# Start-up schedule of the MoE stage: normalisation tile split, in-place residual add, and the ordering of the first experts, shared-expert units and routing products

A Trainium2 kernel in raw Bass, reviewed for correctness before it was run.

## The reference

~~~python
import numpy as np
import jax
import jax.numpy as jnp
def _softmax(x, axis=-1):
    return jax.nn.softmax(x, axis=axis)
def _gelu(x):
    return jax.nn.gelu(x, approximate=True)
def _silu(x):
    return jax.nn.silu(x)
def _sigmoid(x):
    return jax.nn.sigmoid(x)
def _layernorm(x, axis=-1, eps=1e-05):
    m = jnp.mean(x, axis=axis, keepdims=True)
    v = jnp.var(x, axis=axis, keepdims=True)
    return (x - m) / jnp.sqrt(v + eps)
def _scatter_add(tgt, idx, src, axis=0):
    return tgt.at[idx].add(src)
def _segment_sum(src, seg, n):
    return jax.ops.segment_sum(src, seg, n)
kernel_name = 'mk_gnn_ffn_d1_gnn_r16_01e7d6'
def setup_inputs(seed: int=0):
    np.random.seed(seed)
    _w = jnp.asarray
    def _rec_inputs():
        import jax
        import jax.numpy as jnp
        _gk = jax.random.key(seed)
        x = -0.0002117 + 1 * jax.random.normal(jax.random.fold_in(_gk, 1), (625, 512), jnp.float32)
        _s = jax.random.randint(jax.random.fold_in(_gk, 2), (5000,), 0, 625, jnp.int32)
        _d = jax.random.randint(jax.random.fold_in(_gk, 3), (5000,), 0, 625, jnp.int32)
        _loop = jnp.arange(625, dtype=jnp.int32)
        src = jnp.concatenate([_s, _d, _loop])
        dst = jnp.concatenate([_d, _s, _loop])
        _o = jnp.argsort(dst, stable=True)
        src = src[_o]
        dst = dst[_o]
        return (x, src, dst)
    x, src, dst = _rec_inputs()
    def _L0_gnn_setup():
        import jax, jax.numpy as jnp
        import numpy as np
        BN_EPS = 1e-05
        def batch_norm(h, gamma, beta):
            mu = jnp.mean(h, axis=0)
            var = jnp.var(h, axis=0)
            return (h - mu) * jax.lax.rsqrt(var + BN_EPS) * gamma + beta
        key = jax.random.key(seed)
        ks = jax.random.split(key, 6)
        N, E, dim = (3125, 100000, 512)
        hidden = dim * 2
        x = jax.random.normal(ks[0], (N, dim), dtype=jnp.float32)
        edge_index = jax.random.randint(ks[1], (2, E), 0, N, dtype=jnp.int64)
        s1 = 1.0 / np.sqrt(dim)
        s2 = 1.0 / np.sqrt(hidden)
        return {'x': x, 'edge_index': edge_index, 'eps': jnp.float32(0.0), 'W1': jax.random.uniform(ks[2], (dim, hidden), jnp.float32, -s1, s1), 'b1': jnp.zeros((hidden,), jnp.float32), 'g1': jnp.ones((hidden,), jnp.float32), 'be1': jnp.zeros((hidden,), jnp.float32), 'W2': jax.random.uniform(ks[3], (hidden, dim), jnp.float32, -s2, s2), 'b2': jnp.zeros((dim,), jnp.float32), 'g2': jnp.ones((dim,), jnp.float32), 'be2': jnp.zeros((dim,), jnp.float32)}
    _L0_gnn_all = _L0_gnn_setup()
    _L0_gnn_in = {k: v for k, v in _L0_gnn_all.items() if k in ('eps', 'W1', 'b1', 'g1', 'be1', 'W2', 'b2', 'g2', 'be2')}
    del _L0_gnn_all
    def _L0_ffn_setup():
        import jax, jax.numpy as jnp
        import numpy as np
        E = 64
        K = 6
        NS = 2
        D = 512
        F = 512
        def _swiglu_ffn(x, wg, wu, wd):
            return jax.nn.silu(x @ wg) * (x @ wu) @ wd
        key = jax.random.key(seed)
        ks = jax.random.split(key, 8)
        s = 0.02
        return {'hidden_states': jax.random.normal(ks[0], (2, 1024, D), dtype=jnp.float32), 'Wr': jax.random.normal(ks[1], (D, E), dtype=jnp.float32) * s, 'sWg': jax.random.normal(ks[2], (NS, D, F), dtype=jnp.float32) * s, 'sWu': jax.random.normal(ks[3], (NS, D, F), dtype=jnp.float32) * s, 'sWd': jax.random.normal(ks[4], (NS, F, D), dtype=jnp.float32) * s, 'Wg': jax.random.normal(ks[5], (E, D, F), dtype=jnp.float32) * s, 'Wu': jax.random.normal(ks[6], (E, D, F), dtype=jnp.float32) * s, 'Wd': jax.random.normal(ks[7], (E, F, D), dtype=jnp.float32) * s}
    _L0_ffn_all = _L0_ffn_setup()
    _L0_ffn_in = {k: v for k, v in _L0_ffn_all.items() if k in ('Wr', 'sWg', 'sWu', 'sWd', 'Wg', 'Wu', 'Wd')}
    del _L0_ffn_all
    return {'x': x, 'src': src, 'dst': dst, 'L0_gnn_eps': _L0_gnn_in['eps'], 'L0_gnn_W1': _L0_gnn_in['W1'], 'L0_gnn_b1': _L0_gnn_in['b1'], 'L0_gnn_g1': _L0_gnn_in['g1'], 'L0_gnn_be1': _L0_gnn_in['be1'], 'L0_gnn_W2': _L0_gnn_in['W2'], 'L0_gnn_b2': _L0_gnn_in['b2'], 'L0_gnn_g2': _L0_gnn_in['g2'], 'L0_gnn_be2': _L0_gnn_in['be2'], 'L0_ffn_Wr': _L0_ffn_in['Wr'], 'L0_ffn_sWg': _L0_ffn_in['sWg'], 'L0_ffn_sWu': _L0_ffn_in['sWu'], 'L0_ffn_sWd': _L0_ffn_in['sWd'], 'L0_ffn_Wg': _L0_ffn_in['Wg'], 'L0_ffn_Wu': _L0_ffn_in['Wu'], 'L0_ffn_Wd': _L0_ffn_in['Wd']}
def reference(x, src, dst, L0_gnn_eps, L0_gnn_W1, L0_gnn_b1, L0_gnn_g1, L0_gnn_be1, L0_gnn_W2, L0_gnn_b2, L0_gnn_g2, L0_gnn_be2, L0_ffn_Wr, L0_ffn_sWg, L0_ffn_sWu, L0_ffn_sWd, L0_ffn_Wg, L0_ffn_Wu, L0_ffn_Wd):
    import jax
    import jax.numpy as jnp
    def _L0_gnn_ref(x, edge_index, eps, W1, b1, g1, be1, W2, b2, g2, be2):
        import jax, jax.numpy as jnp
        import numpy as np
        BN_EPS = 1e-05
        def batch_norm(h, gamma, beta):
            mu = jnp.mean(h, axis=0)
            var = jnp.var(h, axis=0)
            return (h - mu) * jax.lax.rsqrt(var + BN_EPS) * gamma + beta
        N = x.shape[0]
        src, dst = (edge_index[0], edge_index[1])
        agg = jax.ops.segment_sum(x[src], dst, num_segments=N)
        h = (1.0 + eps) * x + agg
        h = jax.nn.relu(batch_norm(h @ W1 + b1, g1, be1))
        h = h @ W2 + b2
        h = jax.nn.relu(batch_norm(h, g2, be2))
        return x + h
    def _L0_ffn_ref(hidden_states, Wr, sWg, sWu, sWd, Wg, Wu, Wd):
        import jax, jax.numpy as jnp
        import numpy as np
        E = 64
        K = 6
        NS = 2
        D = 512
        F = 512
        def _swiglu_ffn(x, wg, wu, wd):
            return jax.nn.silu(x @ wg) * (x @ wu) @ wd
        B, S, d = hidden_states.shape
        x = hidden_states.reshape(-1, d)
        N = x.shape[0]
        shared = jnp.zeros_like(x)
        for e in range(NS):
            shared = shared + _swiglu_ffn(x, sWg[e], sWu[e], sWd[e])
        logits = x @ Wr
        probs = jax.nn.softmax(logits, axis=-1)
        top_w, top_i = jax.lax.top_k(probs, K)
        top_w = top_w / jnp.sum(top_w, axis=-1, keepdims=True)
        gate = jnp.zeros((N, E), dtype=x.dtype).at[jnp.arange(N)[:, None], top_i].set(top_w)
        routed = jnp.zeros_like(x)
        for e in range(E):
            routed = routed + _swiglu_ffn(x, Wg[e], Wu[e], Wd[e]) * gate[:, e:e + 1]
        out = (shared + routed + x).reshape(B, S, d)
        return out
    edge_index = jnp.stack([src, dst])
    x = x + _L0_gnn_ref(_layernorm(x, axis=-1), edge_index, L0_gnn_eps, L0_gnn_W1, L0_gnn_b1, L0_gnn_g1, L0_gnn_be1, L0_gnn_W2, L0_gnn_b2, L0_gnn_g2, L0_gnn_be2)
    x = x + _L0_ffn_ref(_layernorm(x, axis=-1)[None], L0_ffn_Wr, L0_ffn_sWg, L0_ffn_sWu, L0_ffn_sWd, L0_ffn_Wg, L0_ffn_Wu, L0_ffn_Wd)[0]
    return x
_drawn_inputs = setup_inputs
def setup_inputs(seed=0):
    import zlib
    import numpy as np
    out = dict(_drawn_inputs(seed))
    spreads = {'L0_gnn_b1': (0.0, 2.0),
     'L0_gnn_g1': (1.0, 0.2),
     'L0_gnn_be1': (0.0, 0.294),
     'L0_gnn_b2': (0.0, 2.0),
     'L0_gnn_g2': (1.0, 0.2),
     'L0_gnn_be2': (0.0, 0.1)}
    factors = {'L0_ffn_Wr': 8.0,
     'L0_ffn_Wg': 8.0,
     'L0_ffn_Wu': 8.0,
     'L0_ffn_Wd': 8.0,
     'L0_ffn_sWg': 8.0,
     'L0_ffn_sWu': 8.0,
     'L0_ffn_sWd': 8.0}
    for name, (base, spread) in spreads.items():
        noise = np.random.default_rng([zlib.crc32(name.encode()), seed]).standard_normal(out[name].shape)
        drawn = base * np.exp(spread * noise) if base else spread * noise
        out[name] = jnp.asarray(drawn.astype(out[name].dtype))
    for name, factor in factors.items():
        out[name] = (out[name] * factor).astype(out[name].dtype)
    return out
~~~

## The kernel before

This version passed the check below.

Parts that the change does not touch are left out, as marked.

~~~python
import concourse.bass as bass
from concourse import mybir
from contextlib import ExitStack
f32 = mybir.dt.float32
f32r = mybir.dt.float32r
bf16 = mybir.dt.bfloat16
i16 = mybir.dt.int16
i32 = mybir.dt.int32
u32 = mybir.dt.uint32
ALU = mybir.AluOpType
ACT = mybir.ActivationFunctionType
AX = mybir.AxisListType
def gnn_moe_kernel(nc, x_in, src_in, dst_in, eps_in, W1, b1, g1, be1, W2, b2, g2, be2,
                   Wr, sWg, sWu, sWd, Wg, Wu, Wd, out):
    N, D = x_in.shape
    NE = src_in.shape[0]
    H = W1.shape[1]
    E = Wg.shape[0]
    NS = sWg.shape[0]
    TOPK = 6
    EPS = 1e-5
    P = 125
    T = N // P
    C = NE // P
    assert N == T * P and NE == C * P and D == 512 and H == 2 * D and E == 64
    KD = D // 128
    KH = H // 128
    EVEN = P // 16 * 16
    PARTS = ((0, EVEN), (EVEN, P))
    G = 25
    NG = N // G
    GB = P // G
    U = 5
    NV = NG * U
    NSM = 8
    XROUNDS = -(-C // U) - 1
    HALF = 313
    NP = 2 * HALF
    PART = (HALF, N - HALF)
    BIG, SMALL = 64, 32
    CAP = BIG + SMALL
    AW = D // 2
    HW = AW + D // 4
    MAXOV = 64
    FAR = 1000.0
    NR = 13
    NX = 3
    AHEAD = 3
    FIXED = 6
    NBIG = 22
    ROW_STEPS = [(0, CAP), (12, 80), (NBIG, BIG), (32, 60), (44, 56), (54, 52)]
    LAST = 1
    RANK = (list(range(FIXED)) + list(range(NBIG, E - LAST)) + list(range(FIXED, NBIG)) + list(range(E - LAST, E)))
    ROWS = [[r for a, r in ROW_STEPS if a <= rank][-1] for rank in RANK]
    CAPS = [CAP if rank < NBIG else BIG for rank in RANK]
    BASE_AFTER = 58
    NY = 3
    NEAR = 50
    NREP = 10
    PRE = 3 * 16
    NGU = 2 * KD
    NPIECE = NGU + T
    ctx = ExitStack()
    with ctx:
        base = [-(-nc.sbuf_base // 64) * 64]
        def region(size):
            at = base[0]
            base[0] = at + -(-size // 64) * 64
            assert base[0] <= nc.sbuf_usable_end, base[0]
            return at
        class Region:
            def __init__(self, size):
                self.start, self.end = region(size), 0
# ... lines 74 to 102 left out
        eps1 = m("eps1", [P, 1], f32)
        pidx = m("pidx", [128, 1], f32)
        cmin = m("cmin", [C, 1], f32)
        cmax = m("cmax", [C, 1], f32)
        grp_lo = m("grp_lo", [C, NG], f32)
        grp_hi = m("grp_hi", [C, NG], f32)
        touchf = m("touchf", [C, NG], f32)
        touch = m("touch", [C, NG], bf16)
        rank = m("rank", [C, NG], f32)
        iota_u = m("iota_u", [C, U], f32)
        grp_of = m("grp_of", [P, NV], f32)
        iota_s = m("iota_s", [P, P], i16)
        steps = m("steps", [1, XROUNDS], f32)
        more = m("more", [1, XROUNDS], f32)
        most = m("most", [1, 2], f32)
        rounds_i = m("rounds_i", [1, 1], i32)
        negm = m("negm", [P, T], f32)
        st6 = m("st6", [128, T, 6], f32)
        mv = m("mv", [128, T, 2], f32)
        veps = m("veps", [128, T], f32)
        vroot = m("vroot", [128, T], f32)
        rstd = m("rstd", [128, T], f32)
        vtmp = m("vtmp", [128, T], f32)
        marks = m("marks", [1, T + 2], f32)
        bscale = m("bscale", [128, KH + KD], f32)
        bshift = m("bshift", [128, KH + KD], f32)
        ovrow = m("ovrow", [1, 2 * MAXOV + 1], i32)
        order = m("order", [1, E], i32)
        lidx = m("lidx", [BIG, 1], i32)
        lgate = m("lgate", [128, 1], f32)
        lsv = m("lsv", [P, T], f32)
        lgid = m("lgid", [P, T, 5], bf16)
        gsel = [m(f"gsel{i}", [P, T, 5], bf16) for i in range(2)]
        ntok = m("ntok", [P, T], f32)
        wr_f = m("wr_f", [128, KD, E], f32)
        cntL = m("cntL", [E, 128], f32)
        numL = m("numL", [E, 128], f32)
        iotaAB = m("iotaAB", [128, 2, 128], f32)
        x_sb = rX.place("x_sb", [P, T, D], f32)
        h0 = rH0.place("h0", [P, T, D], f32)
        rH0.rewind()
        xn = rH0.place("xn", [P, T, D], f32)
        rH0.rewind()
        ring_x = rH0.place("ring_x", [128, KD, 512], f32)
# ... lines 147 to 217 left out
        idx_sb = rRt.place("idx_sb", [CAP, E], i32)
        gates = rRt.place("gates", [128, E, 2], f32)
        cntb = rRt.place("cntb", [128, E], f32)
        rOh.at += 0
# ... lines 222 to 227 left out
        ps = ctx.enter_context(nc.psum_tensor("ps", [128, 8, 512], f32))
        x_tab = nc.dram_tensor("x_tab", [N, D], f32, kind="Internal").ap()
        def sem(name):
            return ctx.enter_context(nc.semaphore(name))
# ... lines 232 to 251 left out
        s_h2T, s_x1 = sem("h2_T"), sem("x1_piece")
        s_xn, s_xna, s_xnp, s_xnT = sem("xn_tile"), sem("xn_tile_scalar"), sem("xn_T"), sem("xnT_ready")
        s_wsum, s_wc, s_x1p, s_x1c = sem("router_sums"), sem("router_centred"), sem("x1_T"), sem("x1T_copied")
        s_xtab, s_lg, s_lgc = sem("x_tab_out"), sem("logits"), sem("logits_copied")
        s_shift, s_exp, s_mask, s_pos, s_route = (sem(n) for n in (
            "logits_less_max", "exps", "mask", "positions", "routed"))
        s_oneh, s_prep, s_idx = sem("slot_onehot"), sem("slot_product"), sem("index_ready")
        s_ids, s_gts = sem("first_row_products"), sem("first_gates_ready")
        s_perm, s_moved, s_sorted = (sem(n) for n in ("order_matrix", "order_product", "sorted"))
        s_ovc, s_ovB, s_ov = sem("extra_cols"), sem("extra_spread"), sem("extra_ready")
        s_lv = sem("extra_step")
        s_acc, s_acc0 = sem("base_sum"), sem("first_sum")
        s_sg, s_su, s_sd = sem("shared_gate"), sem("shared_up"), sem("shared_down")
        s_ssilu, s_smul, s_sy = sem("shared_silu"), sem("shared_h"), sem("shared_added")
# ... lines 266 to 286 left out
        PARTED, PIECES = 44, 2
        def pieces(i):
            r, j = items[i]
            return PIECES if r < 2 and j >= PARTED else 1
        uses = [sum(pieces(i) for i in range(s, len(items), NR)) for s in range(NR)]
        def slot_of(r, j):
            return item_of[r, j] % NR
        def landed(r, j):
            i = item_of[r, j]
            return 16 * sum(pieces(a) for a in range(i % NR, i + 1, NR))
        WIDE = [HW if c > BIG else AW for c in CAPS]
        GAP = 2
        SPREAD = 8
        units = [(e, n) for e in range(NS) for n in range(NPIECE)]
        unit_at = {0: units[GAP]}
        late = units[GAP + 1:]
        free = [j for j in range(FIXED, FIXED + E - LAST - NBIG) if j not in (SPREAD + 4, SPREAD + 5)]
        unit_at.update({free[i * len(free) // len(late)]: u for i, u in enumerate(late)})
        AFTER = min(j for j in unit_at if j > SPREAD + 5)
        assert max(unit_at) < BASE_AFTER
        DT = 2
        def xn_ready(engine, t):
            if t < DT:
                engine.wait_ge(s_xn, t + 1)
            else:
                engine.wait_ge(s_xna, t - DT + 1)
        block = ctx.enter_context(nc.Block())
        @block.sync
        def _(sp):
            sp.dma_start(dst_i[:], dst_in.rearrange("(c p) -> c p", p=P)).then_inc(s_edges, 16)
            sp.dma_start(src_i[:], src_in.rearrange("(c p) -> c p", p=P)).then_inc(s_edges, 16)
            for a, b in PARTS:
                sp.dma_start(x_sb[a:b, :, :], x_in.rearrange("(t p) d -> p t d", p=P)[a:b, :, :]).then_inc(s_x, 16)
            for i in range(2):
                sp.dma_start(w1[i][:], w1_of[i]).then_inc(s_w1[i], 16)
            for i in range(2):
                sp.dma_start(w2[i][:], w2_of[i]).then_inc(s_w2[i], 16)
            for r in range(3):
                sp.dma_start(sw[r][:], shared[r][0]).then_inc(s_sw[r], 16)
            done = (s_g, s_u, s_d)
            number = {j: j for j in range(FIXED)}
            for i, (r, j) in enumerate(items):
                if i == 4:
                    sp.wait_ge(s_hT, T)
                if i == 8:
                    sp.wait_ge(s_z, KH)
                if i == 10:
                    sp.wait_ge(s_z, KH + KD)
                if i == 12:
                    for t in range(T):
                        xn_ready(sp, t)
                        for a, b in PARTS:
                            sp.dma_start(x_tab[t * P + a:t * P + b, :], xn[a:b, t, :]).then_inc(s_xtab, 16)
                    sp.wait_ge(s_acc, T)
                    sp.wait_ge(s_xnp, T)
                    sp.wait_ge(s_xtab, 32 * T)
                if i >= NR:
                    r0, j0 = items[i - NR]
                    sp.wait_ge(done[r0], j0 + 1)
                if j not in number:
                    if j == FIXED:
                        sp.wait_ge(s_sorted, 1)
                    number[j] = sp.value_load(order[0:1, RANK[j]:RANK[j] + 1], min_val=0, max_val=E - 1)
                if r == 2 and CAPS[j] == BIG:
                    sp.dma_start(ring[i % NR][:].rearrange("p (h b) n -> p h b n", h=2),
                                 down_pairs[number[j]]).then_inc(s_ring[i % NR], 16)
                else:
                    n = KD // pieces(i)
                    for k in range(0, KD, n):
                        sp.dma_start(ring[i % NR][:, k:k + n, :],
                                     experts[r][number[j]][:, k:k + n, :]).then_inc(s_ring[i % NR], 16)
            sp.wait_ge(s_ov, 1)
            total = sp.value_load(ovrow[0:1, 2 * MAXOV:2 * MAXOV + 1], min_val=0, max_val=MAXOV)
            with sp.If(total > 0):
                with sp.Fori(0, total) as o:
                    e = sp.value_load(ovrow[0:1, bass.ds(o + MAXOV, 1)], min_val=0, max_val=E - 1)
                    sp.wait_ge(s_d, o + E)
                    for r in range(2):
                        sp.dma_start(ring[r][:], experts[r][e]).then_inc(s_ring[r], 16)
                    sp.dma_start(ring[2][:].rearrange("p (h b) n -> p h b n", h=2), down_pairs[e]).then_inc(s_ring[2], 16)
            sp.wait_ge(s_base, 32)
            sp.wait_ge(s_scat, 16 * E)
        @block.gpsimd
        def _(pool):
# ... lines 371 to 415 left out
            def scatter(j):
                pool.wait_ge(s_y, j + 1)
                if j >= 1:
                    pool.wait_ge(s_scat, 16 * j)
                if j == BASE_AFTER + 1:
                    pool.wait_ge(s_base, 32)
                pool.sem_inc(s_go, 1)
# ... lines 423 to 427 left out
            def add_base():
                pool.wait_ge(s_sy, NS * T)
                pool.wait_ge(s_scat, 16 * (BASE_AFTER + 1))
                for a, b in PARTS:
                    g.dma_start(out.rearrange("(t p) d -> p t d", p=P)[a:b, :, :], x_sb[a:b, :, :],
                                accum_op=ALU.add).then_inc(s_base, 16)
            n = 0
            for j in range(E):
# ... lines 436 to 438 left out
                scatter(j)
                if j == BASE_AFTER:
                    for i in range(n, min(E, n + 1)):
                        gather(i)
# ... lines 443 to 460 left out
        def _(act):
# ... lines 462 to 496 left out
            for t in range(T):
                sc.activation(h0_hi[:, t, :], x_sb[:, t, :], ACT.Identity, bias=negm[:, t:t + 1],
                              scale=rstd[0:P, t:t + 1]).then_inc(s_hi, 1)
                sc.activation(h0[:, t, :], x_sb[:, t, :], ACT.Identity, bias=negm[:, t:t + 1],
                              scale=rstd[0:P, t:t + 1]).then_inc(s_h0, 1)
            block_copy(1)
            spread(2)
# ... lines 504 to 563 left out
                    x1_copy(1)
            x1_copy(KD - 1)
            act.wait_ge(s_var, 2 + KH + KD)
            sc.activation(vroot[0:P, :], veps[0:P, :], ACT.Sqrt).then_inc(s_root, 1)
            act.wait_ge(s_lg, 1)
            sc.activation(lg[:, :, 0:E], ps[0:P, 7, 128:128 + T * E].rearrange("p (t e) -> p t e", t=T),
                          ACT.Copy).then_inc(s_lgc, 1)
            def xn_tile(t):
                sc.activation(xn[:, t, :].rearrange("p (k c) -> p k c", k=KD),
                              x_sb[:, t, :].rearrange("p (c k) -> p k c", k=KD), ACT.Identity, bias=negm[:, t:t + 1],
                              scale=rstd[0:P, t:t + 1]).then_inc(s_xna, 1)
            def xn_copy(t):
                act.wait_ge(s_xnp, t + 1)
                sc.activation(xnT[:, :, t * P:(t + 1) * P],
                              ps[:, t % 2, 0:KD * P].rearrange("p (k n) -> p k n", k=KD), ACT.Copy).then_inc(s_xnT, 1)
            act.wait_ge(s_nrm, 2)
            xn_tile(DT)
            for t in range(DT + 1):
                xn_copy(t)
            for t in range(DT + 1, T):
                xn_tile(t)
            act.wait_ge(s_shift, 1)
            for t in range(T):
                last = sc.activation(gate[:, t, :], gate[:, t, :], ACT.Exp, scale=rstd[0:P, t:t + 1])
            last.then_inc(s_exp, 1)
            for t in range(DT + 1, T):
                xn_copy(t)
            def shared_silu(i):
                e, f, h = i // NGU, i % NGU // 2, i % 2
                act.wait_ge(s_sg, i + 1)
                if i == 0:
                    act.wait_ge(s_x1, KD)
                if i == NGU:
                    act.wait_ge(s_sd, T)
                sc.activation(hsT[:, f, h * HALF:h * HALF + PART[h]], ps[:, 5, 0:PART[h]],
                              ACT.Silu).then_inc(s_ssilu, 1)
            def unit(e, n):
                if n < NGU:
                    shared_silu(e * NGU + n)
                if e + 1 < NS:
                    if n == NGU - 1:
                        act.dma_start(sw[0][:], shared[0][e + 1]).then_inc(s_sw[0], 16)
                    if n == NGU:
                        act.wait_ge(s_su, NGU * (e + 1))
# ... lines 608 to 639 left out
            for n in range(GAP):
                unit(*units[n])
            x_copy(0, 0, ROWS[0])
            for j in range(E):
                silu(j, j % 2, WIDE[j])
                if j >= 1:
                    h_copy(j - 1, WIDE[j - 1])
                if j + 1 < E:
                    x_copy(j + 1, (j + 1) % 2, ROWS[j + 1])
                if j in unit_at:
                    unit(*unit_at[j])
                if j >= 1:
                    y_copy(j - 1, (j - 1) % NY, j - NY, CAPS[j - 1])
            h_copy(E - 1, WIDE[E - 1])
            y_copy(E - 1, (E - 1) % NY, E - NY, CAPS[E - 1])
            act.wait_ge(s_ov, 1)
# ... lines 656 to 663 left out
        def _(dve):
# ... lines 665 to 715 left out
            def newton(n, m_):
                link(v.reciprocal(rstd[0:m_, 0:n], vroot[0:m_, 0:n]))
                link(v.tensor_tensor(vtmp[0:m_, 0:n], rstd[0:m_, 0:n], rstd[0:m_, 0:n], ALU.mult))
                link(v.tensor_tensor(vtmp[0:m_, 0:n], vtmp[0:m_, 0:n], veps[0:m_, 0:n], ALU.mult))
                link(v.tensor_scalar(vtmp[0:m_, 0:n], vtmp[0:m_, 0:n], -0.5, 1.5, ALU.mult, ALU.add))
                link(v.tensor_tensor(rstd[0:m_, 0:n], rstd[0:m_, 0:n], vtmp[0:m_, 0:n], ALU.mult))
            def layernorm(dst, src, roots, done, pieces=None):
                if pieces is None:
# ... lines 724 to 732 left out
                newton(T, P)
                v.scalar_tensor_tensor(negm[:], mv[0:P, :, 0], -1.0, rstd[0:P, :], ALU.mult, ALU.mult).then_inc(s_nrm, 1)
                if done is None:
                    return
                for t in range(DT):
                    v.tensor_scalar(dst[:, t, :].rearrange("p (k c) -> p k c", k=KD),
                                    src[:, t, :].rearrange("p (c k) -> p k c", k=KD), mv[0:P, t, 0:1], rstd[0:P, t:t + 1],
                                    ALU.subtract, ALU.mult).then_inc(done, 1)
            block_onehots(0)
# ... lines 742 to 746 left out
            dve.wait_ge(s_x, 32)
            layernorm(None, x_sb, 1, None)
            dve.wait_ge(s_vecT, 2)
            v.tensor_copy(vcols[:], ps[:, 7, 0:3 * (KH + KD)])
# ... lines 751 to 800 left out
            v.tensor_tensor(block, block, ps[:, 6 + (T - 1) % 2, 0:KD * P].rearrange("p (k n) -> p k n", k=KD),
                            ALU.add).then_inc(s_hT, 1)
            v.tensor_tensor(x_sb[:], x_sb[:], h0[:], ALU.add).then_inc(s_acc0, 1)
            dve.wait_ge(s_wsum, 1)
            v.scalar_tensor_tensor(wr_f[:], ps[:, 5, 0:E].unsqueeze(1).broadcast_to([128, KD, E]), -1.0 / D, wr_f[:],
# ... lines 806 to 812 left out
            def bn_scale(i, gam, bet):
                dve.wait_ge(s_root, i + 2)
                newton(1, 128)
                link(v.tensor_tensor(bscale[:, i:i + 1], rstd[:, 0:1], vcols[:, gam:gam + 1], ALU.mult))
                link(v.tensor_tensor(vtmp[:, 0:1], mv[:, 0, 0:1], bscale[:, i:i + 1], ALU.mult))
                v.tensor_tensor(bshift[:, i:i + 1], vcols[:, bet:bet + 1], vtmp[:, 0:1], ALU.subtract).then_inc(s_sc, 1)
# ... lines 819 to 823 left out
            def x1_piece(d):
                dve.wait_ge(s_h2T, d + 1)
                if d == 0:
                    dve.wait_ge(s_acc0, 1)
                v.tensor_tensor(x_sb[:, 0:4, d * 128:(d + 1) * 128], x_sb[:, 0:4, d * 128:(d + 1) * 128],
                                ps[0:P, 4 + d % 2, :].rearrange("p (t n) -> p t n", t=4), ALU.add)
                v.tensor_tensor(x_sb[:, 4, d * 128:(d + 1) * 128], x_sb[:, 4, d * 128:(d + 1) * 128],
                                ps[0:P, 6, d % 2 * 128:(d % 2 + 1) * 128], ALU.add).then_inc(s_x1, 1)
                dve.wait_ge(s_x1, d + 1)
                for t in range(T):
                    v.bn_stats(st4[:, t, d, :], x_sb[:, t, d * 128:(d + 1) * 128])
            NEG = -3.0e38
            v.memset(lg[:, :, E:E + 2], NEG)
            for d in range(KD):
                bn_stats_of(z2[:, d, :], KH + d)
                bn_scale(KH + d, 3 * KH + KD + d, 3 * KH + 2 * KD + d)
                if 1 <= d < KD - 1:
                    x1_piece(d - 1)
                if d == KD - 2:
                    x1_piece(d)
            x1_piece(KD - 1)
            dve.wait_ge(s_x1, KD)
            layernorm(xn, x_sb, 2 + KH + KD, s_xn, st4)
            def add_normed(t):
                xn_ready(dve, t)
                xs = x_sb[:, t, :].rearrange("p (c k) -> p k c", k=KD)
                v.tensor_tensor(xs, xs, xn[:, t, :].rearrange("p (k c) -> p k c", k=KD), ALU.add).then_inc(s_acc, 1)
            dve.wait_ge(s_lgc, 1)
            for t in range(T):
                ins = v.max(top8[:, t, :], lg[:, t, 0:E])
            link(ins)
            v.tensor_tensor(gate[:], lg[:, :, 0:E], top8[:, :, 0:1].broadcast_to([P, T, E]),
                            ALU.subtract).then_inc(s_shift, 1)
            link(v.memset(top8[:, :, TOPK:8], NEG))
            for t in range(T):
                ins = v.match_replace(lmark[:, t, :], top8[:, t, :], lg[:, t, :], -NEG)
            link(ins)
            v.tensor_scalar(maskb[:], lmark[:, :, 0:E], 1.0e38, None, ALU.is_gt).then_inc(s_mask, 1)
            dve.wait_ge(s_mask, 1)
            link(v.tensor_scalar(unm[:], lmark[:, :, 0:E], 1.0e38, None, ALU.is_le))
            dve.wait_ge(s_cst, 20)
            left = lg[:, :, 0:E]
            def gates_of_all():
                dve.wait_ge(s_exp, 1)
# ... lines 868 to 887 left out
            def load_order(e):
# ... lines 889 to 891 left out
                at.append(bass.ds(number, 1))
            def slot_onehot(e):
                if e >= 2:
                    dve.wait_ge(s_prep, e - 1)
# ... lines 896 to 921 left out
            def indices(e):
                dve.wait_ge(s_prep, e + 1)
                a = 2 if CAPS[e] > BIG else 1
                v.tensor_reduce(gates[:, e, 0:a], rows[:, 0:a, 2:5], axis=AX.X, op=ALU.add)
                index_rows(e, a)
            def index_rows(e, a):
# ... lines 928 to 932 left out
            def first_indices(e):
                dve.wait_ge(s_ids, e + 1)
                index_rows(e, 2)
            def first_gates(e):
                dve.wait_ge(s_prep, e + 1)
                v.tensor_reduce(gates[:, e, :], rows[:, :, 2:5], axis=AX.X, op=ALU.add).then_inc(s_gts, 1)
            def extra_counts(lo, hi):
                for (a, r), b in zip(ROW_STEPS, [a for a, r in ROW_STEPS[1:]] + [E]):
# ... lines 941 to 974 left out
            def mult(j, h, ga, gb, wide):
# ... lines 976 to 984 left out
                last.then_inc(s_mul, 1)
            def unit(e, n):
                if n < NGU:
                    i = e * NGU + n
# ... lines 989 to 992 left out
                    v.tensor_tensor(part, part, ps[:, 6, 0:PART[h]], ALU.mult).then_inc(s_smul, 1)
                else:
                    t = n - NGU
                    i = e * T + t
                    dve.wait_ge(s_sd, i + 1)
                    if i == 0:
                        dve.wait_ge(s_acc, T)
                    if i >= T:
                        dve.wait_ge(s_sy, i - T + 1)
                    v.tensor_tensor(x_sb[:, t, :], x_sb[:, t, :], ps[0:P, 5, :], ALU.add).then_inc(s_sy, 1)
            slot_onehot(0)
            first_indices(0)
            slot_onehot(1)
            unit(*units[0])
            first_indices(1)
            gates_of_all()
            unit(*units[1])
            slot_onehot(2)
            first_gates(0)
            first_gates(1)
            indices(2)
            slot_onehot(3)
            add_normed(0)
            add_normed(1)
            mult(0, 0, gates[:, 0, 0:1], gates[:, 0, 1:2], WIDE[0])
            slot_onehot(4)
            fill_slots(FIXED, E)
            sort_keys()
            indices(AHEAD)
            slot_onehot(AHEAD + 2)
            unit(*unit_at[0])
            add_normed(2)
            add_normed(3)
            take_sorted()
            load_order(FIXED)
            add_normed(4)
            for j in range(1, E):
                if j + AHEAD < E:
                    indices(j + AHEAD)
                if j + AHEAD + 2 < E:
                    slot_onehot(j + AHEAD + 2)
                mult(j, j % 2, gates[:, j, 0:1], gates[:, j, 1:2], WIDE[j])
                if j + FIXED < E:
                    load_order(j + FIXED)
                if j in unit_at:
                    unit(*unit_at[j])
                if j == SPREAD:
                    extra_counts(0, NBIG)
                if j == SPREAD + 1:
                    extra_counts(NBIG, E)
                if j == SPREAD + 2:
                    extra_tiles()
                if j == SPREAD + 3:
# ... lines 1046 to 1069 left out
        def _(pe):
# ... lines 1071 to 1091 left out
            def aggregate(from_aT, bank, done):
                for s in range(T):
                    for part in (h0_hi, h0_lo):
                        last = t_.matmul(ps[0:P, bank, :], from_aT[:, s, :], part[:, s, :],
                                         start=(s == 0 and part is h0_hi), stop=(s == T - 1 and part is h0_lo))
                last.then_inc(done, 1)
            def block_aggregate(b):
# ... lines 1099 to 1116 left out
            NVEC = 3 * (KH + KD)
# ... lines 1118 to 1187 left out
            def h2_transpose(d):
# ... lines 1189 to 1191 left out
                for t in range(T):
                    bank, col = (4 + d % 2, t) if t < 4 else (6, d % 2)
                    if t == 4 and d >= 1:
                        pe.wait_ge(s_x1, d)
                    last = t_.transpose(ps[0:P, bank, col * 128:(col + 1) * 128],
# ... lines 1197 to 1213 left out
            pe.wait_ge(s_sw[0], 16)
            def keep_warm(n):
                for _ in range(n):
                    t_.matmul(ps[:, 4, :], ident[:], sw[0][:, 0, :], start=True, stop=True)
            def x1_transpose(d):
# ... lines 1219 to 1223 left out
                for t in range(T):
                    last = t_.transpose(ps[:, q + t // 4, t % 4 * P:(t % 4 + 1) * P], x_sb[:, t, d * 128:(d + 1) * 128],
                                        ident[0:P, 0:P])
                last.then_inc(s_x1p, 1)
            def logits(d):
                pe.wait_ge(s_x1c, d + 1)
                if d == 0:
                    pe.wait_ge(s_wc, 1)
                for t in range(T):
                    last = t_.matmul(ps[0:P, 7, 128 + t * E:128 + (t + 1) * E], xnT[:, d, t * P:(t + 1) * P],
                                     wr_f[:, d, :], start=(d == 0 and t == 0), stop=(d == KD - 1 and t == T - 1))
                if d == KD - 1:
                    last.then_inc(s_lg, 1)
            x1_transpose(0)
            x1_transpose(1)
            logits(0)
            x1_transpose(2)
            logits(1)
            logits(2)
            keep_warm(2)
            h2_transpose(KD - 1)
            keep_warm(2)
            x1_transpose(3)
            keep_warm(1)
            logits(3)
            keep_warm(4)
            def xn_transpose(t):
                xn_ready(pe, t)
                if t >= 2:
                    pe.wait_ge(s_xnT, t - 1)
                for k in range(KD):
                    last = t_.transpose(ps[:, t % 2, k * P:(k + 1) * P], xn[:, t, k * 128:(k + 1) * 128],
                                        ident[0:P, 0:P])
                last.then_inc(s_xnp, 1)
            for t in range(DT + 1):
                xn_transpose(t)
            def positions():
                pe.wait_ge(s_cst, 20)
                pe.wait_ge(s_mask, 1)
                for t in range(T):
                    for s in range(t + 1):
                        t_.matmul(ps[0:P, 7, t * E:(t + 1) * E], before[:] if s == t else ones_b[:, 0:P],
                                  maskb[:, s, :], start=(s == 0), stop=(s == t))
                for s in range(T):
                    last = t_.matmul(ps[:, 7, T * E:(T + 1) * E], ones_b[:], maskb[:, s, :], start=(s == 0),
                                     stop=(s == T - 1))
                last.then_inc(s_pos, 1)
            def slot_product(e):
                pe.wait_ge(s_oneh, e + 1)
                pe.wait_ge(s_idx, e)
                if e == 2:
                    pe.wait_ge(s_gts, 2)
# ... lines 1276 to 1287 left out
            def first_rows(e):
# ... lines 1289 to 1291 left out
                first_product(e, 0, 2, s_ids)
            def first_gates(e):
                if e == 0:
                    pe.wait_ge(s_route, 1)
# ... lines 1296 to 1299 left out
            def extra_spread():
                pe.wait_ge(s_ovc, 3)
                for r in range(3):
                    last = t_.matmul(ps[:, 6, r * MAXOV:(r + 1) * MAXOV], ones_f[0:MAXOV, :], diag[:, r, :],
                                     start=True, stop=True)
                last.then_inc(s_ovB, 1)
            def unit(e, n, parts=(0, 1)):
                if n < NGU:
                    i = e * NGU + n
                    f, h = n // 2, n % 2
                    if 0 in parts:
                        shared_gate(e, n, i, f, h, h * HALF)
                    if 1 in parts:
                        shared_up(e, n, i, f, h, h * HALF)
                else:
                    shared_down(e, n - NGU)
            def shared_gate(e, n, i, f, h, c0):
                if n == 0:
                    pe.wait_ge(s_sw[0], 16 * (e + 1))
                if i == 0:
                    pe.wait_ge(s_xnT, DT + 1)
                elif n == 0:
                    pe.wait_ge(s_sy, T * e)
                else:
                    pe.wait_ge(s_ssilu, i)
                if i == 1:
                    pe.wait_ge(s_xnT, T)
                for k in range(KD):
                    last = t_.matmul(ps[:, 5, 0:PART[h]], sw[0][:, k, f * 128:(f + 1) * 128],
                                     xnT[:, k, c0:c0 + PART[h]], start=(k == 0), stop=(k == KD - 1))
                last.then_inc(s_sg, 1)
            def shared_up(e, n, i, f, h, c0):
                if n == 0:
                    pe.wait_ge(s_sw[1], 16 * (e + 1))
                if i >= 1:
                    pe.wait_ge(s_smul, i)
                for k in range(KD):
                    last = t_.matmul(ps[:, 6, 0:PART[h]], sw[1][:, k, f * 128:(f + 1) * 128],
# ... lines 1338 to 1396 left out
                    pe.wait_ge(s_y, j)
                def big(k):
                    at = (k % 2) * 128 + (k // 2) * BIG
                    return hTj[:, at:at + BIG]
                def small(k):
                    return hTj[:, AW + k * SMALL:AW + (k + 1) * SMALL]
                tiled(3, big, small if wide > AW else None, w, s_d)
            def order_products():
                pe.wait_ge(s_perm, 3)
                pe.wait_ge(s_smul, GAP + 1)
                for i, lhs in enumerate((cntL, numL)):
                    last = t_.matmul(ps[:, 6, i * E:(i + 1) * E], lhs[:], perm[:], start=True, stop=True)
                last.then_inc(s_moved, 1)
            def weights(r, j):
                pe.wait_ge(s_ring[slot_of(r, j)], landed(r, j))
                return ring[slot_of(r, j)]
            unit(*units[0], parts=(0,))
            for t in range(DT + 1, T):
                xn_transpose(t)
            positions()
            unit(*units[0], parts=(1,))
            first_rows(0)
            unit(*units[1], parts=(0,))
            first_rows(1)
            unit(*units[1], parts=(1,))
            x_transpose(0, 0, 16, ROWS[0])
            for j in range(E):
                h = j % 2
                pe.wait_ge(s_xc, j + 1)
                if j >= 1:
                    pe.wait_ge(s_silu, j)
                both = j >= 1
                if both:
                    gate_and_up(xT[h], lambda: weights(0, j), lambda: weights(1, j), j)
                else:
                    gate_up(0, xT[h], weights(0, j), s_g, CAPS[j])
                if j == 0:
                    first_gates(0)
                    first_gates(1)
                    slot_product(2)
                if j >= 1:
                    h_transpose(j - 1, 1 - h, WIDE[j - 1])
                if j + 1 < E:
                    x_transpose(j + 1, (j + 1) % NX, 16 * ((j + 1) // NX + 1), ROWS[j + 1])
                if j == 1:
                    order_products()
                if j >= 1 and j + AHEAD < E:
                    slot_product(j + AHEAD)
                if j == SPREAD + 4:
                    extra_spread()
                if not both:
                    if j >= 1:
                        pe.wait_ge(s_mul, j)
                    gate_up(1, xT[h], weights(1, j), s_u, CAPS[j])
                if j == 0:
                    slot_product(AHEAD)
                if j == AFTER:
                    pe.wait_ge(s_ov, 1)
                if j in unit_at:
                    unit(*unit_at[j])
                if j >= 1:
                    down(j - 1, weights(2, j - 1), WIDE[j - 1])
            h_transpose(E - 1, 1, WIDE[E - 1])
            down(E - 1, weights(2, E - 1), WIDE[E - 1])
            total = pe.value_load(ovrow[0:1, 2 * MAXOV:2 * MAXOV + 1], min_val=0, max_val=MAXOV)
            with pe.If(total > 0):
                with pe.Fori(0, total) as o:
                    pe.wait_ge(s_oneh, o + (E + 1))
                    for t in range(T):
                        last = t_.matmul(ps[:, 7, 0:5], onehot[0][:, t, 0, :], lgid[:, t, :], start=(t == 0),
                                         stop=(t == T - 1))
                    last.then_inc(s_prep, 1)
                    x_transpose(o + E, 0, o * 16 + 16 * (-(-E // NX) + 1), CAP)
                    pe.wait_ge(s_xc, o + (E + 1))
                    pe.wait_ge(s_silu, o + E)
                    pe.wait_ge(s_ring[0], o * 16 + 16 * (uses[0] + 1))
# ... lines 1473 to 1479 left out
_INS = ['x', 'src', 'dst', 'L0_gnn_eps', 'L0_gnn_W1', 'L0_gnn_b1', 'L0_gnn_g1', 'L0_gnn_be1', 'L0_gnn_W2',
        'L0_gnn_b2', 'L0_gnn_g2', 'L0_gnn_be2', 'L0_ffn_Wr', 'L0_ffn_sWg', 'L0_ffn_sWu', 'L0_ffn_sWd',
        'L0_ffn_Wg', 'L0_ffn_Wu', 'L0_ffn_Wd']
def kernel(**inputs):
# ... lines 1484 to 1489 left out
    for name in _INS:
# ... lines 1491 to 1494 left out
        args.append(nc.dram_tensor(f"in_{name}", a.shape, _mybir.dt.from_np(a.dtype), kind="ExternalInput").ap())
    n, d = inputs['x'].shape
    args.append(nc.dram_tensor("out_0", (n, d), _mybir.dt.float32, kind="ExternalOutput").ap())
# ... lines 1498 to 1501 left out
~~~

## The change

The change shortens the stretch between the second layernorm and the steady expert loop. The residual plus normalised input is computed in place as `x * (1 + rstd) - mean * rstd`. DVE then no longer reads `xn`, and the ring slot that shares its memory can be loaded sooner. DVE normalises three tiles instead of two, the routing positions go ahead of the last two transposes, and expert 0's multiply moves forward. The shared unit `unit_at[0]` is interleaved with the early slot products, some warm-up matmuls are dropped, and the base add happens one expert later.

~~~diff
--- before.py
+++ after.py
@@ -52,9 +52,9 @@
     LAST = 1
     RANK = (list(range(FIXED)) + list(range(NBIG, E - LAST)) + list(range(FIXED, NBIG)) + list(range(E - LAST, E)))
     ROWS = [[r for a, r in ROW_STEPS if a <= rank][-1] for rank in RANK]
     CAPS = [CAP if rank < NBIG else BIG for rank in RANK]
-    BASE_AFTER = 58
+    BASE_AFTER = 59
     NY = 3
     NEAR = 50
     NREP = 10
     PRE = 3 * 16
@@ -116,8 +116,9 @@
         more = m("more", [1, XROUNDS], f32)
         most = m("most", [1, 2], f32)
         rounds_i = m("rounds_i", [1, 1], i32)
         negm = m("negm", [P, T], f32)
+        onep = m("onep", [P, T], f32)
         st6 = m("st6", [128, T, 6], f32)
         mv = m("mv", [128, T, 2], f32)
         veps = m("veps", [128, T], f32)
         vroot = m("vroot", [128, T], f32)
@@ -303,9 +304,9 @@
         free = [j for j in range(FIXED, FIXED + E - LAST - NBIG) if j not in (SPREAD + 4, SPREAD + 5)]
         unit_at.update({free[i * len(free) // len(late)]: u for i, u in enumerate(late)})
         AFTER = min(j for j in unit_at if j > SPREAD + 5)
         assert max(unit_at) < BASE_AFTER
-        DT = 2
+        DT = 3
         def xn_ready(engine, t):
             if t < DT:
                 engine.wait_ge(s_xn, t + 1)
             else:
@@ -336,9 +337,8 @@
                     for t in range(T):
                         xn_ready(sp, t)
                         for a, b in PARTS:
                             sp.dma_start(x_tab[t * P + a:t * P + b, :], xn[a:b, t, :]).then_inc(s_xtab, 16)
-                    sp.wait_ge(s_acc, T)
                     sp.wait_ge(s_xnp, T)
                     sp.wait_ge(s_xtab, 32 * T)
                 if i >= NR:
                     r0, j0 = items[i - NR]
@@ -577,18 +577,18 @@
                 sc.activation(xnT[:, :, t * P:(t + 1) * P],
                               ps[:, t % 2, 0:KD * P].rearrange("p (k n) -> p k n", k=KD), ACT.Copy).then_inc(s_xnT, 1)
             act.wait_ge(s_nrm, 2)
             xn_tile(DT)
-            for t in range(DT + 1):
+            for t in range(DT):
                 xn_copy(t)
             for t in range(DT + 1, T):
                 xn_tile(t)
+            for t in range(DT, T):
+                xn_copy(t)
             act.wait_ge(s_shift, 1)
             for t in range(T):
                 last = sc.activation(gate[:, t, :], gate[:, t, :], ACT.Exp, scale=rstd[0:P, t:t + 1])
             last.then_inc(s_exp, 1)
-            for t in range(DT + 1, T):
-                xn_copy(t)
             def shared_silu(i):
                 e, f, h = i // NGU, i % NGU // 2, i % 2
                 act.wait_ge(s_sg, i + 1)
                 if i == 0:
@@ -844,11 +844,10 @@
             x1_piece(KD - 1)
             dve.wait_ge(s_x1, KD)
             layernorm(xn, x_sb, 2 + KH + KD, s_xn, st4)
             def add_normed(t):
-                xn_ready(dve, t)
-                xs = x_sb[:, t, :].rearrange("p (c k) -> p k c", k=KD)
-                v.tensor_tensor(xs, xs, xn[:, t, :].rearrange("p (k c) -> p k c", k=KD), ALU.add).then_inc(s_acc, 1)
+                v.tensor_scalar(x_sb[:, t, :], x_sb[:, t, :], onep[:, t:t + 1], negm[:, t:t + 1],
+                                ALU.mult, ALU.add).then_inc(s_acc, 1)
             dve.wait_ge(s_lgc, 1)
             for t in range(T):
                 ins = v.max(top8[:, t, :], lg[:, t, 0:E])
             link(ins)
@@ -1006,27 +1005,26 @@
             unit(*units[0])
             first_indices(1)
             gates_of_all()
             unit(*units[1])
+            first_gates(0)
             slot_onehot(2)
-            first_gates(0)
+            mult(0, 0, gates[:, 0, 0:1], gates[:, 0, 1:2], WIDE[0])
             first_gates(1)
+            slot_onehot(3)
             indices(2)
-            slot_onehot(3)
-            add_normed(0)
-            add_normed(1)
-            mult(0, 0, gates[:, 0, 0:1], gates[:, 0, 1:2], WIDE[0])
             slot_onehot(4)
             fill_slots(FIXED, E)
             sort_keys()
             indices(AHEAD)
             slot_onehot(AHEAD + 2)
             unit(*unit_at[0])
-            add_normed(2)
-            add_normed(3)
+            dve.wait_ge(s_xna, T - DT)
+            link(v.tensor_scalar(onep[:], rstd[0:P, :], 1.0, None, ALU.add))
+            for t in range(T):
+                add_normed(t)
             take_sorted()
             load_order(FIXED)
-            add_normed(4)
             for j in range(1, E):
                 if j + AHEAD < E:
                     indices(j + AHEAD)
                 if j + AHEAD + 2 < E:
@@ -1239,24 +1237,23 @@
             logits(0)
             x1_transpose(2)
             logits(1)
             logits(2)
-            keep_warm(2)
             h2_transpose(KD - 1)
             keep_warm(2)
             x1_transpose(3)
             keep_warm(1)
             logits(3)
-            keep_warm(4)
+            keep_warm(1)
             def xn_transpose(t):
                 xn_ready(pe, t)
                 if t >= 2:
                     pe.wait_ge(s_xnT, t - 1)
                 for k in range(KD):
                     last = t_.transpose(ps[:, t % 2, k * P:(k + 1) * P], xn[:, t, k * 128:(k + 1) * 128],
                                         ident[0:P, 0:P])
                 last.then_inc(s_xnp, 1)
-            for t in range(DT + 1):
+            for t in range(DT):
                 xn_transpose(t)
             def positions():
                 pe.wait_ge(s_cst, 20)
                 pe.wait_ge(s_mask, 1)
@@ -1316,9 +1313,9 @@
             def shared_gate(e, n, i, f, h, c0):
                 if n == 0:
                     pe.wait_ge(s_sw[0], 16 * (e + 1))
                 if i == 0:
-                    pe.wait_ge(s_xnT, DT + 1)
+                    pe.wait_ge(s_xnT, DT)
                 elif n == 0:
                     pe.wait_ge(s_sy, T * e)
                 else:
                     pe.wait_ge(s_ssilu, i)
@@ -1410,11 +1407,11 @@
             def weights(r, j):
                 pe.wait_ge(s_ring[slot_of(r, j)], landed(r, j))
                 return ring[slot_of(r, j)]
             unit(*units[0], parts=(0,))
-            for t in range(DT + 1, T):
+            positions()
+            for t in range(DT, T):
                 xn_transpose(t)
-            positions()
             unit(*units[0], parts=(1,))
             first_rows(0)
             unit(*units[1], parts=(0,))
             first_rows(1)
@@ -1431,10 +1428,8 @@
                 else:
                     gate_up(0, xT[h], weights(0, j), s_g, CAPS[j])
                 if j == 0:
                     first_gates(0)
-                    first_gates(1)
-                    slot_product(2)
                 if j >= 1:
                     h_transpose(j - 1, 1 - h, WIDE[j - 1])
                 if j + 1 < E:
                     x_transpose(j + 1, (j + 1) % NX, 16 * ((j + 1) // NX + 1), ROWS[j + 1])
@@ -1448,12 +1443,16 @@
                     if j >= 1:
                         pe.wait_ge(s_mul, j)
                     gate_up(1, xT[h], weights(1, j), s_u, CAPS[j])
                 if j == 0:
+                    first_gates(1)
+                    unit(*unit_at[0], parts=(0,))
+                    slot_product(2)
+                    unit(*unit_at[0], parts=(1,))
                     slot_product(AHEAD)
                 if j == AFTER:
                     pe.wait_ge(s_ov, 1)
-                if j in unit_at:
+                if j >= 1 and j in unit_at:
                     unit(*unit_at[j])
                 if j >= 1:
                     down(j - 1, weights(2, j - 1), WIDE[j - 1])
             h_transpose(E - 1, 1, WIDE[E - 1])
~~~

## The check

The check is the build for the chip, then a run in the instruction-level simulator with its race detector on. The run must end, and the outputs must be finite and agree with the reference within bounds. The ways it can end:

A. it passes
B. a data race: two accesses to the same memory (SBUF, PSUM or DRAM) that nothing orders, a PSUM bank conflict among them
C. a semaphore race: a wait that different increments can meet, or an increment or clear that is not ordered with a wait and can change what the wait sees
D. deadlock or hang: instructions wait on each other for ever, whether the build finds the cycle, the simulator stops, or the run times out
E. NaN or inf turns up in an output or on the way
F. wrong values: finite, but they differ from the reference by more than the check allows
G. a read of memory that was never written or still holds another tile's data, or an access out of bounds
H. the build refuses the kernel: no space, an operand or instruction that the hardware rules do not allow, or a check of the builder such as low-precision accumulation
I. the chip stops the program with an error

## The review, before the run

**Ring slot over `xn`.** `sp.wait_ge(s_acc, T)` is removed before item 12. The remaining readers of `xn` are the PE transposes and the `x_tab` DMAs. Both are still waited for, by `s_xnp` at T and `s_xtab` at 32*T. Both writers are covered by `xn_ready(sp, t)`. Safe.

**In-place add.** `negm` is `-mean*rstd`, so `x*onep + negm` equals `x + (x-mean)*rstd` in the natural column order, with no permutation needed.
- ACT's reads of `x_sb` for tiles 3 and 4 end before `dve.wait_ge(s_xna, T - DT)`, which is 2 with exactly two increments.
- That wait also orders DVE's own write of `negm`, because ACT waits for `s_nrm` at 2 before its tiles.
- `onep` is linked before use.
- PE's reads of `x_sb` end before `s_lg`, hence before `s_lgc`.
- The first shared-down unit still waits for `s_acc` at T.

**DT = 3.** `s_xn` gets 3 increments and `s_xna` gets 2. Shared gate 0 reads columns 0 to 312. Three tiles give 375, so `s_xnT >= DT` suffices, and gate 1 still waits for T. Transposes 3 and 4 wait for `s_xnT` at 2 and 3, which frees banks 1 and 0.

**New order around positions.** PE waits for `s_mask` before transposes 3 and 4, and ACT now copies those before the exps. DVE reaches `s_mask` without needing `s_exp`, so there is no cycle. Bank 7 was already emptied through `s_lgc`.

**Expert 0 order on PE and DVE.**
- PE `first_gates(1)` comes after the up product, and DVE `first_gates(0)` comes before `mult(0)`.
- `slot_product(2)` needs `s_oneh` at 3 and `s_gts` at 2. DVE supplies the last of these after `mult(0)`, which needs only PE and ACT work already issued.
- The split unit needs `s_ssilu` at 2 and `s_smul` at 2, both available.
- `slot_product(3)` needs `indices(2)`, which needs `slot_product(2)`. No deadlock found.
- The one-hot buffers are still released by `s_prep` at 1 and 2.

**BASE_AFTER = 59.** `scatter(60)` still waits for the base, and the units all finish earlier. Safe.

**SBUF.** `onep` adds 20 bytes per partition plus padding. The allocator's margin is not visible.

**Least trusted: `gates[:, 0, :]` between `first_gates(0)` and `mult(0)` on DVE.** `first_gates(0)` writes it with a `tensor_reduce` that increments `s_gts`. `mult(0, 0, gates[:, 0, 0:1], gates[:, 0, 1:2], ...)` reads it as per-partition scalars.

Before the change, `indices(2)` stood between them. Its wait for `s_prep` at 3 came from PE's `slot_product(2)`, which waits for `s_gts` at 2, so the write was complete. Now only `slot_onehot(2)` stands between. Its visible wait is `s_prep` at 1, which precedes the write.

The up product for expert 0 is issued on PE before anything seen to wait for `s_gts`. The silu depends only on the gate product. So `s_u` and `s_silu` at 1 prove nothing about this write.

The Trainium skill's VectorE page says the DRAIN does not make a same-engine read after write safe, and names a `[P,1]` statistic used as a scalar operand. This kernel links such pairs in other places: `link(...)`, `dve.wait_ge(s_x1, d + 1)`, and the wait on `s_sy` in the shared-down unit.

On silicon an intervening op may hide it, but a race detector wants a semaphore edge. The body of `mult` and the rest of `slot_onehot` are not shown. A self-wait there would close the gap, though the old order gave no reason for one. Later experts are ordered by `s_idx` through `slot_product`.

Chances: A 32%, B 54%, C 1%, D 5%, E 1%, F 2%, G 1%, H 3%, I 1%.

Forecast: B.

## The result

The version failed with a data race.

~~~text
RaceCondition: Single-core race (core 0)
READ(gates_196) without proper synchronization with prior op WRITE(gates_196) which is DVE instruction #333, but this READ is only synchronized with DVE instructions through #331.
Prior Instruction I-4324 : DVE TensorReduce wait:S[slot_product]>=1 out=[dt.float32@gates_196_set:[[128, 128], [1, 2]]] in=[dt.float32@ps_set+3586:[[4096, 128], [8, 2], [1, 3]]] op=AluOpType.add axis=AxisListType.X  update:S[first_gates_ready]++1
Current Instruction I-4329 : DVE TensorScalarPtr wait:S[up_product]>=1 out=[dt.float32@hs0_148_set:[[384, 128], [1, 256]]] in=[dt.float32@hs0_148_set:[[384, 128], [1, 256]], dt.float32@gates_196_set:[[128, 128], [1, 1]], dt.float32@ps_set+512:[[4096, 128], [1, 256]]] op0=AluOpType.mult reverse0=False op1=AluOpType.mult reverse1=False apply_transpose=False is_tensor_scalar_addr=False is_scalar_tensor_tensor=True is_tensor_tensor_scan=False negate_second_output=False 
~~~

## The repair

A later version passed the same check. Against the failing version:

~~~diff
--- before.py
+++ after.py
@@ -1002,20 +1002,22 @@
             slot_onehot(0)
             first_indices(0)
             slot_onehot(1)
             unit(*units[0])
             first_indices(1)
             gates_of_all()
             unit(*units[1])
             first_gates(0)
             slot_onehot(2)
+            dve.wait_ge(s_gts, 1)
             mult(0, 0, gates[:, 0, 0:1], gates[:, 0, 1:2], WIDE[0])
             first_gates(1)
+            dve.wait_ge(s_gts, 2)
             slot_onehot(3)
             indices(2)
             slot_onehot(4)
             fill_slots(FIXED, E)
             sort_keys()
             indices(AHEAD)
             slot_onehot(AHEAD + 2)
             unit(*unit_at[0])
             dve.wait_ge(s_xna, T - DT)
~~~

## Why

**The fault.** DVE writes the two gate columns of expert 0 and reads from them a few instructions later, with nothing that waits for the write. In the failing version its order is:

- `first_gates(0)`
- `slot_onehot(2)`
- `mult(0, 0, gates[:, 0, 0:1], gates[:, 0, 1:2], WIDE[0])`

**The two instructions.** The prior instruction in the message is the `v.tensor_reduce(gates[:, e, :], rows[:, :, 2:5], axis=AX.X, op=ALU.add).then_inc(s_gts, 1)` of `first_gates`. Its wait is `S[slot_product]>=1`, its output covers two columns, and it increments `first_gates_ready`. By `dve.wait_ge(s_prep, e + 1)` that is e = 0.

The current instruction takes a one-column scalar from `gates_196` at the same place and waits for `S[up_product]>=1`. It belongs to `mult(0, ...)`. The detector can order it only behind DVE instructions through #331, and the write is #333.

**What ordered them before.** At least these two paths did, and the change removed both.

- On DVE, `indices(2)` stood before `mult(0, ...)` and waits for `s_prep` at 3. The third product comes from PE's `slot_product(2)`, which first runs `if e == 2: pe.wait_ge(s_gts, 2)`. Passing `indices(2)` therefore proved both `first_gates` writes complete.
- On PE, `slot_product(2)` stood before `gate_up(1, xT[h], weights(1, j), s_u, CAPS[j])` at j = 0. So `s_u` at 1, which `mult` waits for, also came after that `s_gts` wait.

**What is left after the change.** DVE runs `mult(0, ...)` before `indices(2)`. PE issues the up product first, then `first_gates(1)`, half a shared unit and `slot_product(2)`. `s_u` at 1 no longer says anything about `s_gts`.

The wait shown in `slot_onehot(2)` is `s_prep` at e - 1 = 1. That is the same value `first_gates(0)` itself waited for, so it lies before the write. Standing earlier in the same engine's program does not count as completion for the detector.

**The repair.** `dve.wait_ge(s_gts, 1)` before `mult(0, ...)` removes the reported race. At that point the only increment DVE has issued on `s_gts` is that of `first_gates(0)`, since `first_gates(1)` follows later on DVE. The value 1 thus means that exactly this reduce has completed.

It is a true completion edge, so it cures the fault and does not merely silence the check. It cannot deadlock, because the producer stands earlier on DVE and needs only PE's first-gates product, which PE issues before the up product.

`dve.wait_ge(s_gts, 2)` after `first_gates(1)` has no part in the reported pair. For `gates[:, 1, :]` an edge already existed: `indices(2)` waits for `slot_product(2)`, which waits for `s_gts` at 2, and `mult(1, ...)` comes later. From the lines shown the first wait alone would be enough (not run).

**Not settled.** The message names one race only. Whether the second wait closes another one inside omitted bodies cannot be told, since the two waits were not run apart. Which instruction #331 is, and what lies between I-4324 and I-4329 beyond belonging to this stretch, is not shown either.

## On a chip

Harm is possible in principle: the Trainium skill's VectorE page reports that a `[P,1]` result of `tensor_reduce`, used as the very next op's per-partition scalar with no semaphore, was read stale in every trial on trn2. The same page says one intervening DVE op removed it, and `slot_onehot(2)` stands between here with its body left out. So harm in this order is unlikely but not settled, and no chip run is shown.

## The review in hindsight

The review was right, and for the right reason. The deciding step was to take the pair `first_gates(0)` and `mult(0, ...)` and ask what proves the write complete: "Now only `slot_onehot(2)` stands between. Its visible wait is `s_prep` at 1, which precedes the write." It then checked the reader's other wait and found that `s_u` at 1 comes from PE work ahead of any `s_gts` wait. The tool's message shows exactly that wait on the reading instruction. The first wait of the repair is a self-wait of the kind it said would close the gap.

One gap: it credits the old order to `indices(2)` alone. The old PE order gave a second edge, because `slot_product(2)` with its wait for `s_gts` at 2 stood ahead of `gate_up(1, xT[h], weights(1, j), s_u, CAPS[j])` at j = 0. Moving `indices(2)` alone behind `mult(0, ...)`, with both `first_gates` still ahead of it, would therefore have kept the read ordered through `s_u`; it took the PE move as well, and `first_gates(1)` going behind `mult(0, ...)`. The diff shows all of these moves.

## What to carry to other kernels

When work is reordered on one engine, list for each moved read what proved its producer complete in the old order. A wait that seems to serve another buffer may have carried that proof through a second engine. Do this for both engines' moves together, since an edge that survives one move may fall to the other. A same-engine write and read still need a completion wait or an explicit drain: the race detector does not take program order for completion here, and the VectorE page reports stale reads for a reduce result used at once as a scalar.
